# Longer vector-engine lead over the chunk sums, covering one-hot builds and edge splitting, with the last steps unrolled

A Trainium2 kernel in raw Bass, reviewed for correctness before it was run.

## The reference

~~~python
import numpy as np
import jax
import jax.numpy as jnp
def _softmax(x, axis=-1):
    return jax.nn.softmax(x, axis=axis)
def _gelu(x):
    return jax.nn.gelu(x, approximate=True)
def _silu(x):
    return jax.nn.silu(x)
def _sigmoid(x):
    return jax.nn.sigmoid(x)
def _layernorm(x, axis=-1, eps=1e-05):
    m = jnp.mean(x, axis=axis, keepdims=True)
    v = jnp.var(x, axis=axis, keepdims=True)
    return (x - m) / jnp.sqrt(v + eps)
def _scatter_add(tgt, idx, src, axis=0):
    return tgt.at[idx].add(src)
def _segment_sum(src, seg, n):
    return jax.ops.segment_sum(src, seg, n)
kernel_name = 'mk_gnn_preln_d1_gnn_r8_a14c38'
def setup_inputs(seed: int=0):
    np.random.seed(seed)
    _w = jnp.asarray
    def _rec_inputs():
        import jax
        import jax.numpy as jnp
        _gk = jax.random.key(seed)
        x = -0.000202 + 1 * jax.random.normal(jax.random.fold_in(_gk, 1), (6250, 128), jnp.float32)
        _s = jax.random.randint(jax.random.fold_in(_gk, 2), (50000,), 0, 6250, jnp.int32)
        _d = jax.random.randint(jax.random.fold_in(_gk, 3), (50000,), 0, 6250, jnp.int32)
        _loop = jnp.arange(6250, dtype=jnp.int32)
        src = jnp.concatenate([_s, _d, _loop])
        dst = jnp.concatenate([_d, _s, _loop])
        _o = jnp.argsort(dst, stable=True)
        src = src[_o]
        dst = dst[_o]
        edge_attr_128 = -8.16379e-05 + 0.999858 * jax.random.normal(jax.random.fold_in(_gk, 12), (106250, 128), jnp.float32)
        return (x, src, dst, edge_attr_128)
    x, src, dst, edge_attr_128 = _rec_inputs()
    def _L0_gnn_setup():
        import jax, jax.numpy as jnp
        import numpy as np
        N_NODES = 6250
        N_EDGES = 100000
        F_X = 128
        F_E = 128
        HIDDEN = 512
        F_OUT = 128
        key = jax.random.key(seed)
        k1, k2, k3, k4, k5, k6 = jax.random.split(key, 6)
        nodes = jax.random.normal(k1, (N_NODES, F_X), dtype=jnp.float32)
        edge_attr = jax.random.normal(k2, (N_EDGES, F_E), dtype=jnp.float32)
        senders = jax.random.randint(k3, (N_EDGES,), 0, N_NODES, dtype=jnp.int32)
        receivers = jax.random.randint(k4, (N_EDGES,), 0, N_NODES, dtype=jnp.int32)
        W1 = jax.random.normal(k5, (F_E + F_X, HIDDEN), dtype=jnp.float32) * (1.0 / np.sqrt(F_E + F_X))
        b1 = jnp.zeros((HIDDEN,), dtype=jnp.float32)
        W2 = jax.random.normal(k6, (HIDDEN, F_OUT), dtype=jnp.float32) * (1.0 / np.sqrt(HIDDEN))
        b2 = jnp.zeros((F_OUT,), dtype=jnp.float32)
        return {'nodes': nodes, 'edge_attr': edge_attr, 'senders': senders, 'receivers': receivers, 'W1': W1, 'b1': b1, 'W2': W2, 'b2': b2}
    _L0_gnn_all = _L0_gnn_setup()
    _L0_gnn_in = {k: v for k, v in _L0_gnn_all.items() if k in ('W1', 'b1', 'W2', 'b2')}
    del _L0_gnn_all
    return {'x': x, 'src': src, 'dst': dst, 'edge_attr_128': edge_attr_128, 'L0_gnn_W1': _L0_gnn_in['W1'], 'L0_gnn_b1': _L0_gnn_in['b1'], 'L0_gnn_W2': _L0_gnn_in['W2'], 'L0_gnn_b2': _L0_gnn_in['b2']}
def reference(x, src, dst, edge_attr_128, L0_gnn_W1, L0_gnn_b1, L0_gnn_W2, L0_gnn_b2):
    import jax
    import jax.numpy as jnp
    def _L0_gnn_ref(nodes, edge_attr, senders, receivers, W1, b1, W2, b2):
        import jax, jax.numpy as jnp
        import numpy as np
        N_NODES = 6250
        N_EDGES = 100000
        F_X = 128
        F_E = 128
        HIDDEN = 512
        F_OUT = 128
        agg = jax.ops.segment_sum(edge_attr, receivers, num_segments=N_NODES)
        x = jnp.concatenate([agg, nodes], axis=1)
        h = jax.nn.relu(x @ W1 + b1)
        return h @ W2 + b2
    h = jnp.maximum(_layernorm(x, axis=-1), 0.0)
    x = x + _L0_gnn_ref(h, edge_attr_128, src, dst, L0_gnn_W1, L0_gnn_b1, L0_gnn_W2, L0_gnn_b2)
    return x
_drawn_inputs = setup_inputs
def setup_inputs(seed=0):
    import zlib
    import numpy as np
    out = dict(_drawn_inputs(seed))
    spreads = {'L0_gnn_b1': (0.0, 0.1), 'L0_gnn_b2': (0.0, 0.1)}
    factors = {}
    for name, (base, spread) in spreads.items():
        noise = np.random.default_rng([zlib.crc32(name.encode()), seed]).standard_normal(out[name].shape)
        drawn = base * np.exp(spread * noise) if base else spread * noise
        out[name] = jnp.asarray(drawn.astype(out[name].dtype))
    for name, factor in factors.items():
        out[name] = (out[name] * factor).astype(out[name].dtype)
    return out
~~~

## The kernel before

This version passed the check below.

~~~python
from contextlib import ExitStack
import concourse.bass as bass
from concourse import mybir
P = 128
F32 = mybir.dt.float32
F32R = mybir.dt.float32r
BF16 = mybir.dt.bfloat16
I32 = mybir.dt.int32
ALU = mybir.AluOpType
ACT = mybir.ActivationFunctionType
AX_X = mybir.AxisListType.X
G = 5
CHUNK = P * G
W = 48
SC = 7
BLOCK = 2 * P
LEAD = 3
WIDE = 512
PARTS = [(0, 2), (2, 2), (4, 3)]
BANK = [0, 1, 2, 3, 0, 1, 2, 3, 0, 1, 2, 0, 1, 2]
PLAIN = [0, 2, 4, 5]
HALVED = [1, 3, 5, 6]
POOLED = 6
SINCE = [next(d for d in range(1, 15) if BANK[(i - d) % 14] == BANK[i]) for i in range(14)]
def graph_layer(nc, x, dst, edge_attr, W1, b1, W2, b2, out):
    N, F = x.shape
    E = edge_attr.shape[0]
    H = W1.shape[1]
    HT = H // P
    FULL = E // CHUNK
    REST = E - FULL * CHUNK
    KREST = REST // G
    NCH = FULL + 1
    NB = -(-N // BLOCK)
    NLAST = N - (NB - 1) * BLOCK
    STEPS = NB - 1
    CA, CB = P, NCH - P
    NWIDE = -(-N // WIDE)
    assert F == P and H == HT * P and HT == 4
    assert REST == KREST * G and 0 < KREST <= P and CHUNK % REST == 0
    assert STEPS % 2 == 0 and (STEPS - 1) * SC < NCH <= STEPS * SC and NLAST % 2 == 0
    LASTC = NCH - (STEPS - 1) * SC
    assert LASTC == 6
    def width(b):
        return NLAST // 2 if isinstance(b, int) and b == NB - 1 else P
    with ExitStack() as ctx:
        def sb(name, shape, dt=F32):
            return ctx.enter_context(nc.sbuf_tensor(name, shape, dt))
        def sem(name):
            return ctx.enter_context(nc.semaphore(name))
        edges = sb("edges", [P, 2 * SC, G * F])
        aggT = sb("aggT", [P, NWIDE * WIDE])
        hT = sb("hT", [P, NB * BLOCK])
        xs = sb("xs", [P, NB, 2 * F])
        dstA = sb("dstA", [P, CHUNK], I32)
        dstB = sb("dstB", [CB, CHUNK], I32)
        relA = sb("relA", [P, CHUNK])
        relB = sb("relB", [CB, CHUNK])
        relT = sb("relT", [P, STEPS * SC, G])
        colA = sb("colA", [P, 6])
        colB = sb("colB", [CB, 6])
        limit = sb("limit", [P, 2])
        limit_i = sb("limit_i", [P, 2], I32)
        base_row = sb("base_row", [1, STEPS * SC], I32)
        base_tab = sb("base_tab", [1, STEPS, 8], I32)
        over = sb("over", [1, 1])
        flag = sb("flag", [1, 1], I32)
        onehot = sb("onehot", [P, len(PLAIN), G, W])
        onehot_h = sb("onehot_h", [P, len(HALVED), G, W], BF16)
        rem = sb("rem", [P, len(HALVED), G * F])
        low = sb("low", [P, len(HALVED), G * F], BF16)
        iota_i = sb("iota_i", [P, WIDE], I32)
        iota = sb("iota", [P, WIDE])
        ident = sb("ident", [P, P])
        w1 = sb("w1", [P, 2, H])
        w1_hi = sb("w1_hi", [P, H], F32R)
        w1_lo = sb("w1_lo", [P, H], F32R)
        agg_hi = sb("agg_hi", [P, 2, BLOCK], F32R)
        agg_lo = sb("agg_lo", [P, 2, BLOCK], F32R)
        w2 = sb("w2", [P, HT, F])
        b1_row = sb("b1_row", [HT, P])
        b1_col = sb("b1_col", [P, HT])
        b2_all = sb("b2_all", [P, F])
        stats = sb("stats", [P, 2, 6])
        sums = sb("sums", [P, 2, 2, 2])
        diff = sb("diff", [P, 2, 2])
        diff2 = sb("diff2", [P, 2])
        negmean = sb("negmean", [P, 2])
        shift = sb("shift", [P, 2, 2])
        vareps = sb("vareps", [P, 2])
        half = sb("half", [P, 2])
        rstd = sb("rstd", [P, 2, 2])
        xn = sb("xn", [P, 2, 2, F])
        hidden = [sb(f"hidden{i}", [P, HT, BLOCK]) for i in range(2)]
        outrow = sb("outrow", [P, 2, 2 * F])
        wide_hot = edges[:, 2:6, :].rearrange("p a b -> p (a b)").rearrange("p (g w) -> p g w", g=G)
        wide_dst = sb("wide_dst", [P, G])
        bank = [ctx.enter_context(nc.psum_tensor(f"bank{i}", [P, 512], F32)) for i in range(8)]
        chunk_ps = bank[0:4]
        hid_ps = bank[4:6]
        tr_ps = bank[6]
        out_ps = bank[7]
        dst_landed = sem("dst_landed")
        x_first_landed = sem("x_first_landed")
        x_landed = [sem(f"x_landed{i}") for i in range(2)]
        x_last_landed = sem("x_last_landed")
        weights_landed = sem("weights_landed")
        edges_landed = [sem(f"edges_landed{i}") for i in range(2 * len(PARTS))]
        constants_ready = sem("constants_ready")
        agg_cleared = sem("agg_cleared")
        rel_ready = sem("rel_ready")
        rel_turned = sem("rel_turned")
        columns_turned = sem("columns_turned")
        banks_free = sem("banks_free")
        flag_ready = sem("flag_ready")
        onehot_ready = sem("onehot_ready")
        chunk_summed = sem("chunk_summed")
        agg_added = sem("agg_added")
        stats_done = sem("stats_done")
        stats_ready = sem("stats_ready")
        vareps_done = sem("vareps_done")
        rstd_ready = sem("rstd_ready")
        xn_ready = sem("xn_ready")
        residual_ready = sem("residual_ready")
        w1_hi_ready = sem("w1_hi_ready")
        w1_ready = sem("w1_ready")
        rem_ready = sem("rem_ready")
        low_ready = sem("low_ready")
        pool_rem_ready = sem("pool_rem_ready")
        pool_low_ready = sem("pool_low_ready")
        agg_hi_ready = sem("agg_hi_ready")
        agg_lo_ready = sem("agg_lo_ready")
        h_turned = sem("h_turned")
        hT_ready = sem("hT_ready")
        hidden_summed = sem("hidden_summed")
        hidden_ready = sem("hidden_ready")
        out_summed = sem("out_summed")
        out_added = sem("out_added")
        stored = [sem(f"stored{i}") for i in range(2)]
        vec_step = sem("vec_step")
        pool_step = sem("pool_step")
        wide_dst_ready = sem("wide_dst_ready")
        wide_rel_ready = sem("wide_rel_ready")
        wide_landed = sem("wide_landed")
        wide_hot_ready = sem("wide_hot_ready")
        wide_summed = sem("wide_summed")
        wide_added = sem("wide_added")
        chunks_v = edge_attr[0:FULL * CHUNK, :].rearrange("(c p g) f -> p c (g f)", p=P, g=G)
        rest_v = edge_attr[FULL * CHUNK:E, :].rearrange("(p g) f -> p (g f)", g=G)
        x_v = x[0:(NB - 1) * BLOCK, :].rearrange("(b p j) f -> p b (j f)", p=P, j=2)
        x_last_v = x[(NB - 1) * BLOCK:N, :].rearrange("(p j) f -> p (j f)", j=2)
        out_v = out[0:(NB - 1) * BLOCK, :].rearrange("(b p j) f -> p b (j f)", p=P, j=2)
        out_last_v = out[(NB - 1) * BLOCK:N, :].rearrange("(p j) f -> p (j f)", j=2)
        def at(t, i, n=1):
            return t[:, bass.ds(i, n)]
        def landed(eng, s, par, q, k):
            for i, (k0, n) in enumerate(PARTS):
                if k == k0:
                    eng.wait_ge(edges_landed[par * len(PARTS) + i], 16 * (q + 1))
            if isinstance(s, int) and s == STEPS - 1 and k == LASTC - 1:
                eng.wait_ge(edges_landed[par * len(PARTS) + 2], 16 * (q + 2))
        def is_last(s):
            return isinstance(s, int) and s == STEPS - 1
        def plain(s, k):
            return k not in HALVED or (is_last(s) and k == LASTC - 1)
        def upper(t):
            n = t.shape[-1]
            return t.bitcast(BF16)[:, 1:2 * n:2]
        def take_apart(ops, eng, k, slot, n, rem_sem, low_sem):
            i = HALVED.index(k)
            e = edges[:, slot, :]
            ops.tensor_tensor(rem[:, i, :], e, upper(e), ALU.subtract).then_inc(rem_sem, 1)
            eng.wait_ge(rem_sem, n + 1)
            ops.tensor_tensor(low[:, i, :], rem[:, i, :], upper(rem[:, i, :]), ALU.subtract).then_inc(low_sem, 1)
        block = ctx.enter_context(nc.Block())
        @block.sync
        def _(sp):
            sp.dma_start(dstA[:, :], dst[0:P * CHUNK].rearrange("(c e) -> c e", e=CHUNK)).then_inc(dst_landed, 16)
            sp.dma_start(dstB[0:CB - 1, :],
                         dst[P * CHUNK:FULL * CHUNK].rearrange("(c e) -> c e", e=CHUNK)).then_inc(dst_landed, 16)
            rest = dst[FULL * CHUNK:E].rearrange("(a c e) -> a c e", a=1, c=1)
            sp.dma_start(dstB[CB - 1:CB, :].rearrange("a (c e) -> a c e", e=REST),
                         rest.to_broadcast([1, CHUNK // REST, REST])).then_inc(dst_landed, 16)
            def load(s, par, i, refill=True):
                k0, n = PARTS[i]
                if refill:
                    sp.wait_ge(chunk_summed, (s - 2) * SC + k0 + n)
                sp.dma_start(edges[:, par * SC + k0:par * SC + k0 + n, :],
                             chunks_v[:, bass.ds(s * SC + k0, n), :]
                             ).then_inc(edges_landed[par * len(PARTS) + i], 16)
            def load_x(b, par, q):
                if not isinstance(q, int) or q > 0:
                    sp.wait_ge(x_landed[par], 16 * q)
                sp.dma_start(xs[:, bass.ds(b, 1), :], x_v[:, bass.ds(b, 1), :]).then_inc(x_landed[par], 16)
            def store(n, par, b=None):
                b = n if b is None else b
                sp.wait_ge(out_added, n + 1)
                w = width(b)
                if w == P:
                    sp.dma_start(out_v[:, bass.ds(b, 1), :], outrow[:, par:par + 1, :]).then_inc(stored[par], 16)
                else:
                    sp.dma_start(out_last_v, outrow[0:w, par, :]).then_inc(stored[par], 16)
            for s in range(2):
                for i in range(len(PARTS)):
                    load(s, s, i, refill=False)
            for s in (2, 3):
                for i in range(len(PARTS)):
                    load(s, s % 2, i)
                load_x(s + 1, (s + 1) % 2, 0)
            with sp.Fori(0, 9) as m:
                for par in range(2):
                    s = 2 * m + 4 + par
                    load(s, par, 0)
                    load(s, par, 1)
                    load_x(s + 1, 1 - par, m + 1)
                    store(s - 4, par)
                    load(s, par, 2)
            s = STEPS - 2
            for i in range(len(PARTS)):
                load(s, 0, i)
            load_x(s + 1, 1, 10)
            store(s - 4, 0)
            s = STEPS - 1
            load(s, 1, 0)
            load(s, 1, 1)
            sp.wait_ge(chunk_summed, (s - 2) * SC + 6)
            sp.dma_start(edges[:, SC + 4, :], chunks_v[:, FULL - 1, :]).then_inc(edges_landed[5], 16)
            sp.wait_ge(edges_landed[5], 16 * 12)
            sp.dma_start(edges[0:KREST, SC + 5, :], rest_v).then_inc(edges_landed[5], 16)
            for b in range(s - 4, NB):
                store(b, b % 2)
            sp.wait_ge(stored[0], 16 * 13)
            sp.wait_ge(stored[1], 16 * 12)
            sp.wait_ge(flag_ready, 1)
            again = sp.value_load(flag[0:1, 0:1], min_val=0, max_val=1)
            with sp.If(again > 0):
                with sp.Fori(0, FULL) as c:
                    sp.wait_ge(wide_summed, c * NWIDE + 1)
                    sp.dma_start(edges[:, 0:1, :], chunks_v[:, bass.ds(c, 1), :]).then_inc(wide_landed, 16)
                sp.wait_ge(wide_summed, FULL * NWIDE + 1)
                sp.dma_start(edges[0:KREST, 0, :], rest_v).then_inc(wide_landed, 16)
                with sp.Fori(0, (NB - 1) // 2) as i:
                    store(NB + 2 * i, 1, 2 * i)
                    store(NB + 2 * i + 1, 0, 2 * i + 1)
                store(2 * NB - 1, 1, NB - 1)
                sp.wait_ge(stored[0], 16 * NB)
                sp.wait_ge(stored[1], 16 * NB)
        @block.gpsimd
        def _(pool):
            nc.gpsimd.memset(ident[:, :], 0.0).then_inc(pool_step, 1)
            nc.gpsimd.iota(iota_i[:, :], [[1, WIDE]], base=0, channel_multiplier=0).then_inc(pool_step, 1)
            nc.gpsimd.iota(limit_i[:, 0:1], [[0, 1]], base=-3 * BLOCK, channel_multiplier=BLOCK).then_inc(pool_step, 1)
            nc.gpsimd.iota(limit_i[:, 1:2], [[0, 1]], base=(P - 3) * BLOCK, channel_multiplier=BLOCK).then_inc(pool_step, 1)
            nc.gpsimd.memset(half[:, :], -0.5).then_inc(pool_step, 1)
            pool.wait_ge(pool_step, 5)
            nc.gpsimd.affine_select(out=ident[:, :], in_=ident[:, :], compare_op=ALU.not_equal, fill=1.0,
                                    base=0, pattern=[[-1, P]], channel_multiplier=1).then_inc(constants_ready, 1)
            nc.gpsimd.tensor_copy(limit[:, :], limit_i[:, :]).then_inc(constants_ready, 1)
            nc.gpsimd.tensor_copy(iota[:, :], iota_i[:, :]).then_inc(constants_ready, 1)
            nc.gpsimd.memset(aggT[:, :], 0.0).then_inc(agg_cleared, 1)
            pool.wait_ge(weights_landed, 16 * 4)
            pool.wait_ge(w1_hi_ready, 1)
            nc.gpsimd.tensor_tensor(w1_lo[:, :], w1[:, 0, :], w1_hi[:, :].bitcast(F32), ALU.subtract).then_inc(w1_ready, 1)
            def layernorm(b, par):
                w = width(b)
                pool.wait_ge(stats_ready, b + 1)
                nc.gpsimd.tensor_tensor(diff2[0:w, :], diff[0:w, par, :], diff[0:w, par, :], ALU.mult)
                nc.gpsimd.tensor_scalar(negmean[0:w, :], sums[0:w, par, :, 0], -0.5, 0.0, ALU.mult, ALU.add)
                nc.gpsimd.tensor_scalar(vareps[0:w, :], sums[0:w, par, :, 1], 4.0 / F, 4e-5, ALU.mult,
                                        ALU.add).then_inc(vareps_done, 1)
                pool.wait_ge(vareps_done, 3 * b + 1)
                nc.gpsimd.tensor_tensor(vareps[0:w, :], vareps[0:w, :], diff2[0:w, :], ALU.add).then_inc(vareps_done, 1)
                pool.wait_ge(vareps_done, 3 * b + 2)
                nc.gpsimd.tensor_tensor(rstd[0:w, par, :], vareps[0:w, :], half[0:w, :], ALU.pow).then_inc(vareps_done, 1)
                pool.wait_ge(vareps_done, 3 * b + 3)
                nc.gpsimd.tensor_tensor(shift[0:w, par, :], negmean[0:w, :], rstd[0:w, par, :],
                                        ALU.mult).then_inc(rstd_ready, 1)
                pool.wait_ge(xn_ready, b + 1)
                r = xs[0:w, bass.ds(b, 1), :].rearrange("p b (j f) -> p (b j) f", j=2)
                nc.gpsimd.tensor_tensor(r, r, b2_all[0:w, :].unsqueeze(1).to_broadcast([w, 2, F]),
                                        ALU.add).then_inc(residual_ready, 1)
            def step(s, par, q):
                landed(pool, s, par, q, 4)
                if not isinstance(s, int) or s > 0:
                    pool.wait_ge(chunk_summed, s * SC)
                take_apart(nc.gpsimd, pool, POOLED, par * SC + POOLED, s, pool_rem_ready, pool_low_ready)
                layernorm(s + 1, 1 - par)
            layernorm(0, 0)
            step(0, 0, 0)
            step(1, 1, 0)
            with pool.Fori(1, (STEPS - 2) // 2) as m:
                step(2 * m, 0, m)
                step(2 * m + 1, 1, m)
            step(STEPS - 2, 0, (STEPS - 2) // 2)
            layernorm(NB - 1, 0)
        @block.scalar
        def _(act):
            act.dma_start(xs[:, 0:3, :], x_v[:, 0:3, :]).then_inc(x_first_landed, 16)
            act.dma_start(b1_row[:, :], b1.rearrange("(t p) -> t p", p=P)).then_inc(weights_landed, 16)
            act.dma_start(b2_all[:, :], b2.partition_broadcast(P)).then_inc(weights_landed, 16)
            act.dma_start(w1[:, :, :], W1.rearrange("(t p) h -> p t h", p=P)).then_inc(weights_landed, 16)
            act.dma_start(w2[:, :, :], W2.rearrange("(t p) f -> p t f", p=P)).then_inc(weights_landed, 16)
            act.dma_start(xs[0:NLAST // 2, NB - 1, :], x_last_v).then_inc(x_last_landed, 16)
            def normalise(b, par):
                w = width(b)
                act.wait_ge(rstd_ready, b + 1)
                if not isinstance(b, int) or b >= 2:
                    act.wait_ge(h_turned, b - 1)
                for j in range(2):
                    ins = nc.scalar.activation(
                        xn[0:w, par, j, :], xs[0:w, bass.ds(b, 1), j * F:(j + 1) * F].rearrange("p b f -> p (b f)"),
                        ACT.Relu, bias=shift[0:w, par, j:j + 1], scale=rstd[0:w, par, j:j + 1])
                ins.then_inc(xn_ready, 1)
            def h_out(b):
                w = width(b)
                act.wait_ge(h_turned, b + 1)
                nc.scalar.activation(hT[:, bass.ds(b * BLOCK, 2 * w)], tr_ps[:, 0:2 * w], ACT.Copy,
                                     scale=2.0).then_inc(hT_ready, 1)
            def round_agg(n, par, b, added):
                w = width(b)
                act.wait_ge(agg_added, added)
                if not isinstance(n, int) or n >= 2:
                    act.wait_ge(hidden_summed, 2 * n - 2)
                nc.scalar.activation(agg_hi[:, par, 0:2 * w].rearrange("f (j p) -> f j p", j=2),
                                     aggT[:, bass.ds(b * BLOCK, 2 * w)].rearrange("f (p j) -> f j p", j=2),
                                     ACT.Copy).then_inc(agg_hi_ready, 1)
            def relu(n, par, b, first=False):
                w = width(b)
                for t in range(HT):
                    if t % 2 == 0:
                        act.wait_ge(hidden_summed, 2 * n + t // 2 + 1)
                    if t == 0 and not first:
                        act.wait_ge(out_summed, n - 1)
                    nc.scalar.activation(hidden[par][:, t, 0:2 * w],
                                         hid_ps[t // 2][:, (t % 2) * 2 * w:(t % 2 + 1) * 2 * w], ACT.Relu,
                                         bias=b1_col[:, t:t + 1]).then_inc(hidden_ready, 1)
            act.wait_ge(columns_turned, 1)
            nc.scalar.activation(b1_col[:, :], tr_ps[:, 0:HT], ACT.Copy).then_inc(hidden_ready, HT)
            act.wait_ge(hidden_ready, HT)
            nc.scalar.activation(w1_hi[:, :], w1[:, 0, :], ACT.Copy).then_inc(w1_hi_ready, 1)
            def step(s, par):
                h_out(s)
                if not isinstance(s, int) or s > 0:
                    round_agg(s - 1, 1 - par, s - 1, s * SC + 3)
                normalise(s + 1, 1 - par)
                if not isinstance(s, int) or s > 0:
                    relu(s - 1, 1 - par, s - 1, first=isinstance(s, int) and s < 3)
            normalise(0, 0)
            for s in range(3):
                step(s, s % 2)
            with act.Fori(1, (STEPS - 2) // 2) as m:
                step(2 * m + 1, 1)
                step(2 * m + 2, 0)
            step(STEPS - 1, 1)
            h_out(NB - 1)
            for b in (NB - 2, NB - 1):
                round_agg(b, b % 2, b, NCH)
            for b in (NB - 2, NB - 1):
                relu(b, b % 2, b)
            act.wait_ge(flag_ready, 1)
            again = act.value_load(flag[0:1, 0:1], min_val=0, max_val=1)
            with act.If(again > 0):
                act.wait_ge(wide_added, NCH * NWIDE + 1)
                def again_block(n, par, b):
                    round_agg(n, par, b, NCH)
                    relu(n, par, b)
                with act.Fori(0, (NB - 1) // 2) as i:
                    again_block(NB + 2 * i, 1, 2 * i)
                    again_block(NB + 2 * i + 1, 0, 2 * i + 1)
                again_block(2 * NB - 1, 1, NB - 1)
        @block.vector
        def _(dve):
            links = [0]
            def link(ins):
                links[0] += 1
                ins.then_inc(vec_step, 1)
                dve.wait_ge(vec_step, links[0])
            def build(c, s, k):
                hot = onehot[:, PLAIN.index(k), :, :] if plain(s, k) else onehot_h[:, HALVED.index(k), :, :]
                nc.vector.tensor_tensor(
                    hot, at(relT, c).rearrange("p c g -> p (c g)").unsqueeze(2).to_broadcast([P, G, W]),
                    iota[:, 0:W].unsqueeze(1).to_broadcast([P, G, W]), ALU.is_equal).then_inc(onehot_ready, 1)
            def statistics(b, par):
                w = width(b)
                for j in range(2):
                    ins = nc.vector.bn_stats(stats[0:w, j, :], xs[0:w, bass.ds(b, 1), j * F:(j + 1) * F]
                                             .rearrange("p b f -> p (b f)"))
                ins.then_inc(stats_done, 1)
                dve.wait_ge(stats_done, b + 1)
                nc.vector.tensor_tensor(sums[0:w, par, :, :], stats[0:w, :, 1:3], stats[0:w, :, 4:6], ALU.add)
                nc.vector.tensor_tensor(diff[0:w, par, :], stats[0:w, :, 1], stats[0:w, :, 4],
                                        ALU.subtract).then_inc(stats_ready, 1)
            def rest_of_agg(n, par, b):
                w = width(b)
                dve.wait_ge(agg_hi_ready, n + 1)
                split = lambda t: t.rearrange("f (j p) -> f j p", j=2)
                nc.vector.tensor_tensor(split(agg_lo[:, par, 0:2 * w]),
                                        aggT[:, bass.ds(b * BLOCK, 2 * w)].rearrange("f (p j) -> f j p", j=2),
                                        split(agg_hi[:, par, 0:2 * w].bitcast(F32)), ALU.subtract).then_inc(agg_lo_ready, 1)
            def parts(s, par, q, k):
                if plain(s, k) or k == POOLED:
                    return
                landed(dve, s, par, q, [k0 for k0, _ in PARTS if k0 <= k][-1])
                take_apart(nc.vector, dve, k, par * SC + k, s * (len(HALVED) - 1) + HALVED.index(k), rem_ready, low_ready)
            def add_chunk(c, base, slot, first=False):
                dve.wait_ge(chunk_summed, c + 1)
                if not first:
                    dve.wait_ge(agg_added, c)
                win = aggT[:, bass.ds(base, W)]
                nc.vector.tensor_tensor(win, chunk_ps[BANK[slot]][:, 0:W], win, ALU.add).then_inc(agg_added, 1)
            def finish(n, par, b, q, again=False):
                w = width(b)
                dve.wait_ge(out_summed, n + 1)
                if not again:
                    dve.wait_ge(residual_ready, n + 1)
                if not isinstance(q, int) or q > 0:
                    dve.wait_ge(stored[par], 16 * q)
                nc.vector.tensor_tensor(outrow[0:w, par, :], out_ps[0:w, 0:2 * F],
                                        xs[0:w, bass.ds(b, 1), :].rearrange("p b f -> p (b f)"),
                                        ALU.add).then_inc(out_added, 1)
            def step(s, par, q):
                last = is_last(s)
                _, bases = nc.values_load_multi_w_load_instructions(
                    base_tab[0:1, bass.ds(s, 1), :].rearrange("a s k -> a (s k)"), engines=[dve.engine], min_val=0,
                    max_val=N - 1, skip_runtime_bounds_check_because="clamped when written")
                for k in range(LASTC if last else SC):
                    c = s * SC + k
                    if k + LEAD < SC and (not last or k + LEAD < LASTC):
                        build(c + LEAD, s, k + LEAD)
                    elif not last:
                        build(c + LEAD, s + 1, k + LEAD - SC)
                    if k + 2 < SC and (not last or k + 2 < LASTC):
                        parts(s, par, q, k + 2)
                    elif not last:
                        parts(s + 1, 1 - par, q + par, k + 2 - SC)
                    add_chunk(c, bases[k], par * SC + k, first=isinstance(c, int) and c == 0)
                    if k == 2:
                        if last:
                            dve.wait_ge(x_last_landed, 16)
                        elif not isinstance(s, int) or s >= 2:
                            dve.wait_ge(x_landed[1 - par], 16 * q)
                        statistics(s + 1, 1 - par)
                    if k == 3 and (not isinstance(s, int) or s >= 2):
                        finish(s - 2, par, s - 2, q - 1)
                    if k == 4 and (not isinstance(s, int) or s >= 1):
                        rest_of_agg(s - 1, 1 - par, s - 1)
            dve.wait_ge(dst_landed, 48)
            for d, col, rel in ((dstA, colA, relA), (dstB, colB, relB)):
                link(nc.vector.tensor_reduce(col[:, 0:1], d[:, :], AX_X, ALU.min))
                link(nc.vector.tensor_reduce(col[:, 1:2], d[:, :], AX_X, ALU.max))
                nc.vector.tensor_scalar(rel[:, :], d[:, :], col[:, 0:1], None, ALU.subtract).then_inc(rel_ready, 1)
            dve.wait_ge(constants_ready, 3)
            dve.wait_ge(rel_turned, 1)
            def turned(done):
                nc.vector.tensor_copy(relT[:, 0:P, 0:4].rearrange("p c g -> p g c"),
                                      chunk_ps[0][:, :].rearrange("p (g c) -> p g c", c=P))
                nc.vector.tensor_copy(relT[:, 0:P, 4], chunk_ps[1][:, 0:P])
                nc.vector.tensor_copy(relT[:, P:NCH, :].rearrange("p c g -> p g c"),
                                      chunk_ps[1][:, P:P + G * CB].rearrange("p (g c) -> p g c", c=CB)).then_inc(done, 1)
            turned(banks_free)
            for col, n, lim in ((colA, P, limit[:, 0:1]), (colB, CB, limit[0:CB, 1:2])):
                nc.vector.scalar_tensor_tensor(col[:, 2:3], col[:, 1:2], float(-(W - 1)), col[:, 0:1], ALU.add, ALU.subtract)
                link(nc.vector.scalar_tensor_tensor(col[:, 3:4], col[:, 0:1], float(-SC), lim, ALU.mult, ALU.add))
                nc.vector.tensor_tensor(col[:, 4:5], col[:, 2:3], col[:, 3:4], ALU.max).then_inc(rel_ready, 1)
            dve.wait_ge(columns_turned, 2)
            link(nc.vector.memset(base_row[:, :], 0))
            link(nc.vector.tensor_scalar(base_row[:, 0:NCH], hid_ps[0][0:1, 0:NCH], 0.0, float(N - 1), ALU.max, ALU.min))
            link(nc.vector.memset(base_tab[:, :, :], 0))
            nc.vector.tensor_copy(base_tab[:, :, 0:SC], base_row[:, :].rearrange("a (s k) -> a s k", k=SC))
            link(nc.vector.tensor_reduce(over[:, :], hid_ps[0][0:1, 256:256 + NCH], AX_X, ALU.max))
            nc.vector.tensor_scalar(flag[:, :], over[:, :], 0.0, None, ALU.is_gt).then_inc(flag_ready, 1)
            dve.wait_ge(flag_ready, 1)
            dve.wait_ge(x_first_landed, 16)
            statistics(0, 0)
            for c in range(LEAD):
                build(c, 0, c)
            parts(0, 0, 0, 1)
            dve.wait_ge(agg_cleared, 1)
            for s in range(5):
                step(s, s % 2, s // 2)
            with dve.Fori(2, (STEPS - 2) // 2) as m:
                step(2 * m + 1, 1, m)
                step(2 * m + 2, 0, m + 1)
            step(STEPS - 1, 1, (STEPS - 1) // 2)
            for b in (NB - 2, NB - 1):
                rest_of_agg(b, b % 2, b)
            for b in range(NB - 3, NB):
                finish(b, b % 2, b, b // 2)
            again = dve.value_load(flag[0:1, 0:1], min_val=0, max_val=1)
            with dve.If(again > 0):
                for col, rel, d in ((colA, relA, dstA), (colB, relB, dstB)):
                    hot = edges[0:rel.shape[0], 1, 0:CHUNK]
                    nc.vector.tensor_scalar(hot, rel[:, :], float(W), None, ALU.is_ge).then_inc(wide_dst_ready, 1)
                    nc.vector.tensor_scalar(col[:, 5:6], col[:, 0:1], 1.0, None, ALU.add).then_inc(wide_dst_ready, 1)
                    dve.wait_ge(wide_dst_ready, 2 if rel is relA else 4)
                    nc.vector.scalar_tensor_tensor(rel[:, :], rel[:, :], col[:, 5:6], hot, ALU.add,
                                                   ALU.mult).then_inc(wide_rel_ready, 1)
                    dve.wait_ge(wide_rel_ready, 1 if rel is relA else 2)
                dve.wait_ge(wide_summed, 1)
                turned(wide_added)
                def wide(c):
                    with dve.Fori(0, NWIDE) as j:
                        n = c * NWIDE + j
                        dve.wait_ge(wide_added, n + 1)
                        nc.vector.tensor_scalar(wide_dst[:, :], at(relT, c).rearrange("p c g -> p (c g)"),
                                                wide_base[:, bass.ds(j, 1)], None, ALU.subtract).then_inc(wide_dst_ready, 1)
                        dve.wait_ge(wide_dst_ready, 4 + n + 1)
                        nc.vector.tensor_tensor(wide_hot[:, :, :], wide_dst[:, :].unsqueeze(2).to_broadcast([P, G, WIDE]),
                                                iota[:, :].unsqueeze(1).to_broadcast([P, G, WIDE]),
                                                ALU.is_equal).then_inc(wide_hot_ready, 1)
                        dve.wait_ge(wide_summed, n + 2)
                        win = aggT[:, bass.ds(j * WIDE, WIDE)]
                        nc.vector.tensor_tensor(win, chunk_ps[0][:, :], win, ALU.add).then_inc(wide_added, 1)
                wide_base = xn[:, 0, 0, 0:NWIDE]
                for j in range(NWIDE):
                    nc.vector.memset(wide_base[:, j:j + 1], float(j * WIDE + 1)).then_inc(wide_rel_ready, 1)
                dve.wait_ge(wide_rel_ready, 2 + NWIDE)
                with dve.Fori(0, NCH) as c:
                    wide(c)
                def again_block(n, par, b, q):
                    rest_of_agg(n, par, b)
                    finish(n, par, b, q, again=True)
                with dve.Fori(0, (NB - 1) // 2) as i:
                    again_block(NB + 2 * i, 1, 2 * i, i + NB // 2)
                    again_block(NB + 2 * i + 1, 0, 2 * i + 1, i + NB // 2 + 1)
                again_block(2 * NB - 1, 1, NB - 1, NB - 1)
        @block.tensor
        def _(pe):
            def turn_rel():
                for g in range(4):
                    nc.tensor.transpose(chunk_ps[0][:, g * P:(g + 1) * P], relA[:, g:CHUNK:G], ident[:, :])
                nc.tensor.transpose(chunk_ps[1][:, 0:P], relA[:, 4:CHUNK:G], ident[:, :])
                for g in range(G):
                    ins = nc.tensor.transpose(chunk_ps[1][:, P + g * CB:P + (g + 1) * CB], relB[:, g:CHUNK:G],
                                              ident[0:CB, 0:CB])
                return ins
            def sum_chunk(c, s, par, q, k):
                kp = KREST if isinstance(c, int) and c == NCH - 1 else P
                slot = par * SC + k
                landed(pe, s, par, q, k)
                pe.wait_ge(onehot_ready, c + 1)
                if not isinstance(c, int) or c >= SINCE[slot]:
                    pe.wait_ge(agg_added, c - SINCE[slot] + 1)
                sums_ps = chunk_ps[BANK[slot]][:, 0:W]
                if plain(s, k):
                    for g in range(G):
                        ins = nc.tensor.matmul(sums_ps, edges[0:kp, slot, g * F:(g + 1) * F],
                                               onehot[0:kp, PLAIN.index(k), g, :], start=(g == 0), stop=(g == G - 1))
                else:
                    i = HALVED.index(k)
                    if k == POOLED:
                        pe.wait_ge(pool_low_ready, s + 1)
                    else:
                        pe.wait_ge(low_ready, s * (len(HALVED) - 1) + i + 1)
                    high, middle = upper(edges[:, slot, :]), upper(rem[:, i, :])
                    for g in range(G):
                        hot, cols = onehot_h[:, i, g, :], slice(g * F, (g + 1) * F)
                        nc.tensor.matmul(sums_ps, high[:, cols], hot, start=(g == 0), stop=False)
                        nc.tensor.matmul(sums_ps, middle[:, cols], hot, start=False, stop=False)
                        ins = nc.tensor.matmul(sums_ps, low[:, i, cols], hot, start=False, stop=(g == G - 1))
                ins.then_inc(chunk_summed, 1)
            def turn_x(b, par, first=False):
                w = width(b)
                pe.wait_ge(xn_ready, b + 1)
                if not first:
                    pe.wait_ge(hT_ready, b)
                for j in range(2):
                    ins = nc.tensor.transpose(tr_ps[:, j * w:(j + 1) * w], xn[0:w, par, j, :], ident[0:w, 0:w])
                ins.then_inc(h_turned, 1)
            def layer1(n, par, b):
                w = width(b)
                pe.wait_ge(agg_lo_ready, n + 1)
                for t in range(HT):
                    if t % 2 == 0:
                        pe.wait_ge(hidden_ready, n * HT + t + 2)
                    o = hid_ps[t // 2][:, (t % 2) * 2 * w:(t % 2 + 1) * 2 * w]
                    cols = slice(t * P, (t + 1) * P)
                    nc.tensor.matmul(o, w1[:, 1, cols], hT[:, bass.ds(b * BLOCK, 2 * w)], start=True, stop=False)
                    nc.tensor.matmul(o, w1_hi[:, cols], agg_hi[:, par, 0:2 * w], start=False, stop=False)
                    nc.tensor.matmul(o, w1_hi[:, cols], agg_lo[:, par, 0:2 * w], start=False, stop=False)
                    ins = nc.tensor.matmul(o, w1_lo[:, cols], agg_hi[:, par, 0:2 * w], start=False, stop=True)
                    if t % 2 == 1:
                        ins.then_inc(hidden_summed, 1)
            def layer2(n, par, b):
                w = width(b)
                if not isinstance(n, int) or n > 0:
                    pe.wait_ge(out_added, n)
                for j in range(2):
                    for t in range(HT):
                        if j == 0:
                            pe.wait_ge(hidden_ready, (n + 1) * HT + t + 1)
                        ins = nc.tensor.matmul(out_ps[0:w, j * F:(j + 1) * F], hidden[par][:, t, j * w:(j + 1) * w],
                                               w2[:, t, :], start=(t == 0), stop=(t == HT - 1))
                ins.then_inc(out_summed, 1)
            def step(s, par, q):
                for k in range(LASTC if is_last(s) else SC):
                    sum_chunk(s * SC + k, s, par, q, k)
                    if k == 0:
                        turn_x(s, par, first=isinstance(s, int) and s == 0)
                    if k == 1 and (not isinstance(s, int) or s >= 2):
                        layer2(s - 2, par, s - 2)
                    if k == 5 and (not isinstance(s, int) or s >= 1):
                        pe.wait_ge(hT_ready, s)
                        layer1(s - 1, 1 - par, s - 1)
            pe.wait_ge(constants_ready, 1)
            pe.wait_ge(weights_landed, 64)
            nc.tensor.transpose(tr_ps[:, 0:HT], b1_row[:, :], ident[0:HT, 0:HT]).then_inc(columns_turned, 1)
            pe.wait_ge(rel_ready, 2)
            turn_rel().then_inc(rel_turned, 1)
            pe.wait_ge(rel_ready, 4)
            for i, col in ((0, 0), (256, 4)):
                nc.tensor.transpose(hid_ps[0][0:1, i:i + P], colA[:, col:col + 1], ident[:, :])
                ins = nc.tensor.transpose(hid_ps[0][0:1, i + P:i + NCH], colB[:, col:col + 1], ident[0:CB, 0:CB])
            ins.then_inc(columns_turned, 1)
            pe.wait_ge(banks_free, 1)
            pe.wait_ge(hidden_ready, HT)
            pe.wait_ge(flag_ready, 1)
            pe.wait_ge(w1_ready, 1)
            for s in range(3):
                step(s, s % 2, s // 2)
            with pe.Fori(1, (STEPS - 2) // 2) as m:
                step(2 * m + 1, 1, m)
                step(2 * m + 2, 0, m + 1)
            step(STEPS - 1, 1, (STEPS - 1) // 2)
            turn_x(NB - 1, 0)
            layer2(NB - 3, 0, NB - 3)
            pe.wait_ge(hT_ready, NB)
            for b in (NB - 2, NB - 1):
                layer1(b, b % 2, b)
            for b in (NB - 2, NB - 1):
                layer2(b, b % 2, b)
            again = pe.value_load(flag[0:1, 0:1], min_val=0, max_val=1)
            with pe.If(again > 0):
                pe.wait_ge(wide_rel_ready, 2)
                turn_rel().then_inc(wide_summed, 1)
                def wide(c, kp):
                    with pe.Fori(0, NWIDE) as j:
                        n = c * NWIDE + j
                        pe.wait_ge(wide_landed, 16 * (c + 1))
                        pe.wait_ge(wide_hot_ready, n + 1)
                        for g in range(G):
                            ins = nc.tensor.matmul(chunk_ps[0][:, :], edges[0:kp, 0, g * F:(g + 1) * F],
                                                   wide_hot[0:kp, g, :], start=(g == 0), stop=(g == G - 1))
                        ins.then_inc(wide_summed, 1)
                with pe.Fori(0, FULL) as c:
                    wide(c, P)
                wide(FULL, KREST)
                def again_block(n, par, b):
                    layer1(n, par, b)
                    layer2(n, par, b)
                with pe.Fori(0, (NB - 1) // 2) as i:
                    again_block(NB + 2 * i, 1, 2 * i)
                    again_block(NB + 2 * i + 1, 0, 2 * i + 1)
                again_block(2 * NB - 1, 1, NB - 1)
_INS = ["x", "dst", "edge_attr_128", "L0_gnn_W1", "L0_gnn_b1", "L0_gnn_W2", "L0_gnn_b2"]
def kernel(**inputs):
    import numpy as _np
    import concourse.bacc as _bacc
    from concourse import mybir as _mybir
    from concourse.bass_utils import run_bass_kernel_spmd as _run
    nc = _bacc.Bacc("TRN2", target_bir_lowering=False, num_devices=1)
    arrays, args = {}, []
    for name in _INS:
        a = _np.ascontiguousarray(inputs[name])
        arrays[f"in_{name}"] = a
        args.append(nc.dram_tensor(f"in_{name}", a.shape, _mybir.dt.from_np(a.dtype), kind="ExternalInput").ap())
    out = nc.dram_tensor("out_rows", inputs["x"].shape, F32, kind="ExternalOutput").ap()
    graph_layer(nc, *args, out)
    r = _run(nc, [arrays], core_ids=[0])
    return r.results[0]["out_rows"]
~~~

## The change

The vector engine prepares each chunk of edges before the tensor engine sums it. It builds a one-hot matrix and, for some chunks, splits the float32 edge rows into bf16 pieces. The change raises the lead from three chunks (two for the splitting) to six for both, so the tensor engine finds its operands ready. Steps 21 and 22 leave the dynamic loop, as step 23 already had, so that the final chunk's different operand form is chosen while the kernel is written.

~~~diff
--- before.py
+++ after.py
@@ -13,9 +13,9 @@
 CHUNK = P * G
 W = 48
 SC = 7
 BLOCK = 2 * P
-LEAD = 3
+LEAD = 6
 WIDE = 512
 PARTS = [(0, 2), (2, 2), (4, 3)]
 BANK = [0, 1, 2, 3, 0, 1, 2, 3, 0, 1, 2, 0, 1, 2]
 PLAIN = [0, 2, 4, 5]
@@ -426,14 +426,12 @@
                 for k in range(LASTC if last else SC):
                     c = s * SC + k
                     if k + LEAD < SC and (not last or k + LEAD < LASTC):
                         build(c + LEAD, s, k + LEAD)
-                    elif not last:
+                        parts(s, par, q, k + LEAD)
+                    elif not last and not (is_last(s + 1) and k + LEAD - SC >= LASTC):
                         build(c + LEAD, s + 1, k + LEAD - SC)
-                    if k + 2 < SC and (not last or k + 2 < LASTC):
-                        parts(s, par, q, k + 2)
-                    elif not last:
-                        parts(s + 1, 1 - par, q + par, k + 2 - SC)
+                        parts(s + 1, 1 - par, q + par, k + LEAD - SC)
                     add_chunk(c, bases[k], par * SC + k, first=isinstance(c, int) and c == 0)
                     if k == 2:
                         if last:
                             dve.wait_ge(x_last_landed, 16)
@@ -473,16 +471,17 @@
             dve.wait_ge(x_first_landed, 16)
             statistics(0, 0)
             for c in range(LEAD):
                 build(c, 0, c)
-            parts(0, 0, 0, 1)
+                parts(0, 0, 0, c)
             dve.wait_ge(agg_cleared, 1)
             for s in range(5):
                 step(s, s % 2, s // 2)
-            with dve.Fori(2, (STEPS - 2) // 2) as m:
+            with dve.Fori(2, (STEPS - 4) // 2) as m:
                 step(2 * m + 1, 1, m)
                 step(2 * m + 2, 0, m + 1)
-            step(STEPS - 1, 1, (STEPS - 1) // 2)
+            for s in range(STEPS - 3, STEPS):
+                step(s, s % 2, s // 2)
             for b in (NB - 2, NB - 1):
                 rest_of_agg(b, b % 2, b)
             for b in range(NB - 3, NB):
                 finish(b, b % 2, b, b // 2)
~~~

## The check

The check is the build for the chip, then a run in the instruction-level simulator with its race detector on. The run must end, and the outputs must be finite and agree with the reference within bounds. The ways it can end:

A. it passes
B. a data race: two accesses to the same memory (SBUF, PSUM or DRAM) that nothing orders, a PSUM bank conflict among them
C. a semaphore race: a wait that different increments can meet, or an increment or clear that is not ordered with a wait and can change what the wait sees
D. deadlock or hang: instructions wait on each other for ever, whether the build finds the cycle, the simulator stops, or the run times out
E. NaN or inf turns up in an output or on the way
F. wrong values: finite, but they differ from the reference by more than the check allows
G. a read of memory that was never written or still holds another tile's data, or an access out of bounds
H. the build refuses the kernel: no space, an operand or instruction that the hardware rules do not allow, or a check of the builder such as low-precision accumulation
I. the chip stops the program with an error

## The review, before the run

The sizes are E = 106250, CHUNK = 640, FULL = 166, REST = 10, NCH = 167, NB = 25, STEPS = 24 and LASTC = 6.

**One-hot reuse (least trusted place).** `onehot` and `onehot_h` hold one slot per k, so the ring is seven deep. `build(c + 6)` overwrites the slot of chunk c-1. It comes just after `add_chunk(c-1)`, whose `dve.wait_ge(chunk_summed, c + 1)` means `chunk_summed >= c` when evaluated for c-1. That increment sits on the last matmul of chunk c-1, and matmuls complete in order, so every read is finished. The margin is exactly zero, but it is sufficient. A lead of seven would race.

**`rem` and `low` reuse.** `parts` for chunk c+6 overwrites the pieces of chunk c-1, and the same wait covers it. The vector engine's own earlier read of `rem` is ordered through `low_ready`, the PE and `chunk_summed`. Index 3 belongs to Pool and is untouched.

**Build count.** The prologue builds 6. Each of steps 0 to 22 builds 7: k = 0 builds the same step's 6, and k = 1..6 build the next step's 0..5. The total is 6 + 161 = 167. The last step builds none, because 6 < LASTC is false. The new guard `k + LEAD - SC >= LASTC` never fires. Order is ascending, so `onehot_ready >= c + 1` on the PE names the right build.

**Split count.** Chunks k = 1, 3, 5 of steps 0 to 22 give 69, and k = 1, 3 of step 23 give 71. The PE's last wait is 23*3 + 1 + 1 = 71. The value n passed to `take_apart` rises by one per call, so the `rem_ready` waits match.

**Last chunk's form.** Chunk 166 (step 23, k = 5) is plain and is now built in step 22 at k = 6. Step 22 is an integer there, so `is_last(s + 1)` holds and the build goes to `onehot[:, 3]`, which the PE reads. `parts(23, 1, 11, 5)` returns early. Had step 22 stayed dynamic, the build would have gone to `onehot_h`. Step 22's own k = 5 is built in step 21 as halved, matching the PE's dynamic step 22.

**Loop bounds.** `dve.Fori(2, 10)` runs steps 5 to 20, and 21, 22, 23 follow with (par, q) = (1, 10), (0, 11), (1, 11), as before. The `x_landed` waits of 160 and 176 match the tenth and eleventh loads.

**Deadlock.** The vector engine now waits earlier for edges.
- At (s, 2) it needs load(s+1, 0), which needs `chunk_summed >= 7(s-1)+2`; it already has 7s+2.
- At (s, 4) it needs load(s+1, 1), which needs 7(s-1)+4; this is met.
- At (s, 6) it needs load(s+1, 2), behind `store(s-3)`. That store needs `finish(s-3)`, done at (s-1, 3), and the load needs `chunk_summed >= 7s`, also met.
- For step 23, SP's `store(18)` needs `finish(18)`, done in step 20.

No wait points forward. Pool's `take_apart` and `layernorm`, ACT's `round_agg` and `relu`, and the PE's `layer1` and `layer2` keep their places relative to `add_chunk`.

**Edge buffers.** A refill waits for `chunk_summed`, the PE waits for `low_ready`, and that follows the vector engine's read. Apart from the two tail DMAs of step 23 on `edges_landed[5]`, the same chain orders each `edges_landed` wait before the next DMA on that semaphore.

**Orderings that came through the shorter lead.** PSUM chunk banks have the explicit `agg_added` wait with SINCE. `out_ps` has `out_added`. `sums` and `diff` are ordered through `pool_low_ready` and `chunk_summed`, not through the lead.

**Bounds and numerics.** The largest relT column is 166 of 168. The arithmetic and summation order are unchanged. Register use in the loop body is of the same kind as before, and integer-step unrolling already existed.

A 90%, B 3%, C 1%, D 2%, E 0.5%, F 1.5%, G 0.5%, H 1%, I 0.5%.

Forecast: A

## The result

The version passed the check.

## An earlier try

An earlier version of this change failed with a data race:

~~~text
RaceCondition: Single-core race (core 0)
READ(edges) without proper synchronization with prior op WRITE(edges) that updates edges_landed5 to 208, but this READ only waited on edges_landed5 >= 192. The prior op is SDMA packets on HWDGE queue of SP (qSPDynamicHW) engines 0,1 (#115 on engine 0).
Prior Instruction I-217 :  SP DMACopy wait:S[edges_landed5]>=192 out=[dt.float32@edges_set+7680:[[8960, 2], [1, 640]]] in=[dt.float32@in_edge_attr_128_set+13598720:[[640, 2], [1, 640]]] queue=qSPDynamicHW mode=Copy oob_is_err=True cce_op=AluOpType.bypass single_packet=False ant_dge_precooked=True  update:S[edges_landed5]+=16
Current Instruction I-1715 : DVE TensorTensor wait:S[edges_landed5]>=R[DVE_tmp_1375] out=[dt.float32@rem_set+1280:[[2560, 128], [1, 640]]] in=[dt.float32@edges_set+7680:[[8960, 128], [1, 640]], dt.bfloat16@edges_set+15361:[[17920, 128], [2, 640]]] op=AluOpType.subtract  update:S[rem_ready]++1
~~~

From that version to this one:

~~~diff
--- before.py
+++ after.py
@@ -428,7 +428,7 @@
                     if k + LEAD < SC and (not last or k + LEAD < LASTC):
                         build(c + LEAD, s, k + LEAD)
                         parts(s, par, q, k + LEAD)
-                    elif not last:
+                    elif not last and not (is_last(s + 1) and k + LEAD - SC >= LASTC):
                         build(c + LEAD, s + 1, k + LEAD - SC)
                         parts(s + 1, 1 - par, q + par, k + LEAD - SC)
                     add_chunk(c, bases[k], par * SC + k, first=isinstance(c, int) and c == 0)
@@ -476,10 +476,11 @@
             dve.wait_ge(agg_cleared, 1)
             for s in range(5):
                 step(s, s % 2, s // 2)
-            with dve.Fori(2, (STEPS - 2) // 2) as m:
+            with dve.Fori(2, (STEPS - 4) // 2) as m:
                 step(2 * m + 1, 1, m)
                 step(2 * m + 2, 0, m + 1)
-            step(STEPS - 1, 1, (STEPS - 1) // 2)
+            for s in range(STEPS - 3, STEPS):
+                step(s, s % 2, s // 2)
             for b in (NB - 2, NB - 1):
                 rest_of_agg(b, b % 2, b)
             for b in range(NB - 3, NB):
~~~

## Which parts matter

Each of these was run through the same check:

- the change without its part at lines 17 to 17 (from `LEAD = 3`) of the kernel before: passed the check
- the change without its part at lines 430 to 435 (from `elif not last:`) of the kernel before: failed with a data race ("RaceCondition: Single-core race (core 0) / WRITE(rem) without proper synchronization with prior op READ(rem) which is PE instruction #44, but this WRITE is only synchronized with PE instructions through #20. / Prior Instruction I-2218 :  PE Matmult out=[dt.float32@bank3_set:[[512, 128], [1, 48]]] in=[dt.bfloat16@onehot_h_set+240:[[960, 128], [1, 48]], dt.bfloat16@rem_set+1281:[[5120, 128], [2, 128]]] start_tensor_calc=False stop_tensor_calc=False tile_size=(128, 128) tile_position=(0, 0) ")
- the change without its part at lines 477 to 477 (from `parts(0, 0, 0, 1)`) of the kernel before: deadlocked ("DeadlockException: Deadlock detected! / simulate(): machine quiescent with 47 timeline(s) still parked — deadlock: /   core 0 I-2199: parked on DeviceAcquire { device: Engine { engine: PE, component: WAIT_STAGE }, role: OTHER, parts: DeviceParts { mask: 65535, mode: 0 } }")

## Why

The riskiest places are the reuse of the one-hot and remainder slots, the last chunk, and the prologue. The runs decide the last two.

**Last chunk.** Chunk 166 is step 23, k = 5. Only two partitions of it are loaded, by a second DMA on `edges_landed[5]`. `plain(s, k)` recognises it only through `is_last(s)`, which needs an integer s.

With LEAD = 6 this chunk is prepared at step 22, k = 6. In the earlier try, step 22 was the last trip of `dve.Fori(2, (STEPS - 2) // 2)` with m = 10. The expression `s + 1` was then not an integer, so `parts` treated k = 5 as halved and split slot 12.

Its `landed` wait was 16 * (11 + 1) = 192. The tail DMA itself waits for 192 and lifts the semaphore to 208. Slot 12 starts at element 12 * 640 = 7680, and `rem` index 2 starts at 1280. Both offsets stand in the printed race.

Now the loop ends at step 20 and steps 21 to 23 have integer s. `parts(23, 1, 11, 5)` therefore returns at `if plain(s, k) or k == POOLED`. The build goes to `onehot[:, 3]`, which the PE reads after its own wait for 208.

The added guard is inert. k + LEAD - SC is at most 5, which is below LASTC, and `is_last(s + 1)` is false for a loop register. By reading, the unrolling is the repair; no run separates the two.

**Slot reuse.** `build(c + 6)` and `parts` for chunk c+6 overwrite what chunk c-1 used. `add_chunk(c-1)` has already passed `dve.wait_ge(chunk_summed, c + 1)`, which for c-1 means c. That increment is on chunk c-1's last matmul. The Trainium skill's TensorE page says matmuls complete in program order, so the earlier reads are done. There is no slack: a lead of seven would overwrite chunk c's slot before its wait (not run).

**Splits paired with builds.** With the old body of lines 430 to 435 restored, the prologue splits k = 1, 3, 5 and step 0 then splits k = 3 again at k = 1. The detector's numbers fit this, counting PE transposes and matmuls:
- 15 set-up transposes plus 5 for chunk 0 give #20, the point reached through `add_chunk(0)`.
- 2 transposes of `turn_x`, 15 matmuls for chunk 1 and 5 for chunk 2 give #42, so #44 is chunk 3's first `middle` matmul.
- It reads `rem` index 1, the slot written a second time.

**Prologue count.** `take_apart` waits for `rem_ready` to reach n + 1, so every split must be issued once and in order. With only `parts(0, 0, 0, 1)` restored, k = 3 and k = 5 of step 0 are never split. At step 0, k = 2 the vector engine splits step 1's k = 1 with n = 3. That raises `rem_ready` to 2, and the engine then waits for 4.

This wait stands before its second `low_ready` increment and before `add_chunk(2)`. The PE, at chunk 3, waits for `low_ready >= 2`. So the PE waits for the vector engine, which waits for increments that only its own later splits, behind this wait, could make. The tool text shows a parked PE instruction but does not name its semaphore.

In the version checked, the prologue issues n = 0, 1, 2. Each of steps 0 to 21 then issues three in ascending order and step 22 issues two. That is 71 in all, the count in the PE's last `low_ready` wait.

**Lead itself.** The rest of the change with LEAD = 3 also passed, so the restructured loop is not tied to six.

**Not settled.** No run leaves out the guard alone or the unrolling alone; the run with lines 430 to 435 restored lacks the guard but also has the old splitting code. Nothing shown says whether the fallback under `If(again > 0)` ran, or whether the longer lead saves time.

## On a chip

The pass says nothing about speed on a chip. The Trainium skill's SBUF page says a vector instruction with two SBUF inputs contends with a GpSimd instruction that reads SBUF; how the vector engine's earlier splits then meet Pool's split and layernorm work there is not shown.

## The review in hindsight

The forecast was right. Two steps decided it: the zero-margin proof for the one-hot ring ("The margin is exactly zero, but it is sufficient") and the tracing of chunk 166 into the now integer step 22. The counts of 167 builds and 71 splits closed the questions over `onehot_ready`, `rem_ready` and `low_ready`, and the two failing left-out runs show how much hangs on those splits.

The counterfactual is true but incomplete. The review wrote: "Had step 22 stayed dynamic, the build would have gone to `onehot_h`." That suggests a wrong operand. The earlier try failed first on `edges`: the dynamic `parts` also split slot 12, after a wait for 192 while the tail DMA raises the semaphore to 208. The extra wait in `landed`, `16 * (q + 2)`, needs an integer s equal to the last step and k equal to 5. `parts` passes the start of the load part, 4 here, so that wait does not apply in it; reading shows this without a run. The review also called the new guard one that never fires, which reading bears out.

## What to carry to other kernels

When a lead is lengthened in a software pipeline, find the trip that now prepares the special last item, and check that this trip still knows at build time that the item is special. A test such as `isinstance(s, int)` silently gives the ordinary form inside a dynamic loop, with the ordinary semaphore count. Move prologue and body together: a preparation issued twice raced here, and two left out deadlocked on a cumulative count. Then compare the lead with the ring depth, and name the wait that frees the slot about to be overwritten.
